# A change to a kernel

A Trainium2 kernel in raw Bass. Each change is traced through the code before it is run; then its result is given, and at the end why.

## The inputs

The reference program's inputs, by name, type and shape:

~~~text
x: float32 [4, 256, 64, 64]
L0_conv_wb: float32 [32, 512]
L0_conv_bb: float32 [32]
L0_conv_wc: float32 [32, 512]
L0_conv_bc: float32 [32]
L0_conv_wd: float32 [256, 512]
L0_conv_bd: float32 [256]
L0_conv_alpha: float32 []
L1_conv_w3: float32 [256, 1, 3, 3]
L1_conv_b3: float32 [256]
L1_conv_w5: float32 [256, 1, 5, 5]
L1_conv_b5: float32 [256]
L1_conv_w7: float32 [256, 1, 7, 7]
L1_conv_b7: float32 [256]
L1_conv_w_pw: float32 [256, 768]
L1_conv_b_pw: float32 [256]
L1_conv_w_a1: float32 [64, 256]
L1_conv_b_a1: float32 [64]
L1_conv_w_a2: float32 [3, 64]
L1_conv_b_a2: float32 [3]
~~~

## The kernel

This version passes the check below. Parts that the changes do not touch are left out, as marked.

~~~python
from contextlib import ExitStack
import numpy as np
import concourse.bass as bass
from concourse import mybir
F32, F16 = mybir.dt.float32, mybir.dt.float16
ALU = mybir.AluOpType
ACT = mybir.ActivationFunctionType
X, XY = mybir.AxisListType.X, mybir.AxisListType.XY
B, C, H, W = 4, 256, 64, 64
N = H * W
P = 128
CT = C // P
C8 = C // 8
KT = 2 * CT
GN_GROUP = 8
CHUNK = 512
NCH = N // CHUNK
KEYT = N // P
NB = CHUNK // P
ROWS = CHUNK // W
GC, WIN, TO = 8, 16, 10
TAPS = 7
NT = -(-H // TO)
# ... lines 24 to 27 left out
GN_MAX = 182.0
XS = 16.0
WS = 2048.0
MAXROW = 32768.0
QK_TOP = 4096.0
P_TOP = 512.0
DV_SHIFT = 2.0 ** -8
DV_SCALE = XS * WS * DV_SHIFT
KW = 256.0
EPS = 1e-5
def build(nc, x, wall, w7, wpw, wa1, wa2, cols, rows, consts, out):
    ctx = ExitStack()
    with ctx:
        def sb(name, shape, dt=F32):
            return ctx.enter_context(nc.sbuf_tensor(name, shape, dt))
        def sem(name):
            return ctx.enter_context(nc.semaphore(name))
        x1w = nc.dram_tensor("x1w", [B, C, WIN, NT, W], F32)
# ... lines 46 to 54 stand in the diff
        wh = sb("wh", [P, KT, C + 2 * C8], F16)
        wl = sb("wl", [P, KT, C + 2 * C8], F16)
        w7s = sb("w7s", [P, CT, 3, 49])
        wpws = sb("wpws", [P, 3 * CT, C])
        wa1s = sb("wa1s", [P, CT, 64])
        wa2s = sb("wa2s", [64, 3])
        col = sb("col", [P, 12])
        row = sb("row", [P, 64 + 3 + 1 + 49])
        BD, BPW, DWB, BBC, BA1 = 0, 2, 4, 10, 11
        bbrow, ba2r, alpha, cnt = row[:, 0:64], row[:, 64:67], row[:, 67:68], row[:, 68:117]
        small = sb("small", [P, 16])
        escale = sb("escale", [P, 1])
        lnp = sb("lnp", [P, 1])
        epst = sb("epst", [P, 1])
        qk_scale = sb("qk_scale", [64, 1])
# ... lines 70 to 76 stand in the diff
        hx = sb("hx", [P, CT, ROWS + 2, W])
        gcur = sb("gcur", [P, CT, 2])
        pairs = [sb(f"pairs_{o}", [P, CT, (ROWS + 1) * W]) for o in ("sum", "max")]
        threes = [sb(f"threes_{o}", [P, CT, ROWS, W + 2]) for o in ("sum", "max")]
        pooled = [sb(f"pooled_{o}", [P, CT, CHUNK]) for o in ("sum", "max")]
        cath = sb("cath", [P, KT, N], F16)
        catl = sb("catl", [P, KT, N], F16)
        vh = sb("vh", [P, KEYT, C + 2], F16)
        vl = sb("vl", [P, KEYT, C], F16)
        bq = sb("bq", [P, N], F16)
        ck = sb("ck", [P, N], F16)
        qk32 = sb("qk32", [64, CHUNK])
# ... lines 89 to 93 left out
        NW = C + 2 * C8
        wraw = flatp[:, 0:KT * NW].rearrange("p (k n) -> p k n", k=KT)
        wabs = flatp[:, KT * NW:2 * KT * NW].rearrange("p (k n) -> p k n", k=KT)
        wtot = flatp[:, 2 * KT * NW:(2 * KT + 1) * NW]
        wscale = flatp[:, (2 * KT + 1) * NW:(2 * KT + 2) * NW]
        mx = sb("mx", [P, NB, NCH])
# ... lines 100 to 116 stand in the diff
        tmpw = sb("tmpw", [P, CT, 3, 49])
        uker = sb("uker", [P, CT, ULEN], F16)
        svec = sb("svec", [P, CT, 4])
        hbc = sb("hbc", [64, P])
        vker = flatp[:, 0:NG * SEG * 16 // 2].bitcast(F16)\
            .rearrange("p (g q j) -> p g q j", g=NG, q=SEG)
        sin = sb("sin", [P, NG, 2])
# ... lines 124 to 133 stand in the diff
        s_setp = sem("setup_product_ready")
        s_seta = sem("setup_activation_ready")
# ... lines 136 to 142 stand in the diff
        s_gcur = sem("pool_scalars_copied")
        s_pool = sem("pool_chain")
        s_cat = sem("pooled_rows_ready")
        s_qkps = sem("query_key_product_ready")
        s_qk32 = sem("query_key_scaled")
        s_qkh = sem("query_key_high_ready")
        s_qk = sem("query_key_low_ready")
        s_vps = sem("value_product_ready")
        s_vhi = sem("value_high_ready")
        s_vlo = sem("value_low_ready")
# ... lines 153 to 166 left out
        s_xr = sem("residual_loaded")
# ... lines 168 to 172 left out
        s_l1p = sem("layer1_product_ready")
# ... lines 174 to 187 left out
        ts, ds = bass.ts, bass.ds
        def part(eng):
            eng.sem_inc(s_part, 1)
        def chain(eng, s, start, parted=False):
            def link(ins):
                link.count += 1
                ins.then_inc(s, 1)
                eng.wait_ge(s, start + link.count)
                if parted:
                    part(eng)
# ... lines 198 to 203 stand in the diff
                   if max(ROWS * g, TO * t - 3) < min(ROWS * g + ROWS, TO * t - 3 + WIN)] for g in range(NCH)]
        stores = [CT * sum(len(p) for p in pieces[:g]) for g in range(NCH + 1)]
        U_LOADS = WIN + 2
        Y_STORES = NT
        SP_STORES = 4
# ... lines 209 to 215 stand in the diff
            three = threes[kind]
            inner = three[:, :, :, 1:W + 1]
            link(eng.tensor_tensor(two, hx[:, :, 0:n - 1, :], hx[:, :, 1:n, :], op))
            if first:
                link(eng.tensor_copy(inner[:, :, 0, :], two[:, :, 0, :]))
            if last:
                link(eng.tensor_copy(inner[:, :, ROWS - 1, :], two[:, :, n - 2, :]))
            link(eng.tensor_tensor(inner[:, :, first:first + n - 2, :], two[:, :, 0:n - 2, :], hx[:, :, 2:n, :], op))
            link(eng.tensor_tensor(cols2, three[:, :, :, 0:W + 1], three[:, :, :, 1:W + 2], op))
            ins = eng.tensor_tensor(pooled[kind][:].rearrange("p t (r w) -> p t r w", w=W),
                                    cols2[:, :, :, 0:W], three[:, :, :, 2:W + 2], op)
            if kind == 0:
                link(ins)
            return ins
        def store_y(eng, b, gi, u, some, s_stored):
            eng.wait_ge(s_y, 2 + b * NG + gi + 1)
            for t in some:
                m = min(TO, H - TO * t)
                eng.dma_start(bass.AP(out.tensor, b * (C * N) + gi * (GC * N) + t * TO * W,
                                      [[W, m], [N, GC], [1, W]]),
                              yo[0:m * GC, u, t, :]).then_inc(s_stored[u], 16)
        @block.vector
        def _(dve):
# ... lines 239 to 241 left out
            V.memset(epst[:], EPS).then_inc(s_xfree, 2)
            V.memset(m2[:], 0.0).then_inc(s_vlo, 4)
# ... lines 244 to 246 left out
            link(V.memset(zeros, 0.0))
            hops["zeros"] = link.count
            link(V.memset(ones[:], 1.0))
# ... lines 250 to 319 stand in the diff
                dve.wait_ge(s_cat, n)
# ... lines 321 to 337 stand in the diff
            def max_pass(b):
                with dve.Fori(0, NB) as nb:
                    for c in range(NCH):
                        max_step(b * N // 16 + nb * NCH + c, mx[:, nb, c:c + 1], c % 2)
            def max_finish(r):
                dve.wait_ge(s_mfree, 2 + MAXSTEPS * (r + 1))
                dve.wait_ge(s_mrow, r)
                V.tensor_reduce(nmax[:], mx[:], X, ALU.max, negate=True).then_inc(s_mchain, 1)
                dve.wait_ge(s_mchain, 2 * r + 1)
                V.tensor_scalar(m2[:, :, 0], nmax[:], 1.0 / MAXROW, None, ALU.mult).then_inc(s_mchain, 1)
# ... lines 348 to 350 left out
            def low_part(s, i):
                dve.wait_ge(s_exp, s + 1)
                V.tensor_tensor(pl[i], p32[i], ph[i], ALU.subtract).then_inc(s_lo, 1)
            def finish(b, g, r):
                dve.wait_ge(s_xr, 16 * (r + 1))
                for t in range(CT):
                    V.tensor_scalar(xin[:, 0, t, :], xin[:, 0, t, :], gnp[:, b, t, 2:3], gnp[:, b, t, 3:4],
                                    ALU.mult, ALU.add).then_inc(s_xk, 1)
                dve.wait_ge(s_xk, CT * (r + 1))
                for t in range(CT):
                    dve.wait_ge(s_turn, CT * r + t + 1)
                    V.scalar_tensor_tensor(x1c[:, t, :], aux[t][:], vdesc[:, t:t + 1], xin[:, 0, t, :],
                                           ALU.mult, ALU.add).then_inc(s_x1, 1)
# ... lines 364 to 370 stand in the diff
            def group(b, g, with_finish, with_next, pool_next):
                r = b * NCH + g
                s0 = r * KEYT
# ... lines 374 to 408 left out
            def layer1(b):
                link = chain(dve, s_l1, b * N_L1)
                T, S, M, A, SUB = V.tensor_tensor, V.scalar_tensor_tensor, ALU.mult, ALU.add, ALU.subtract
# ... lines 412 to 499 left out
            def convolution(b, with_max):
# ... lines 501 to 505 left out
                def prepare(gi, u, loads):
# ... lines 507 to 514 left out
                    V.tensor_tensor(tmat[:, u], vker[:, gi, :, 0:TO].unsqueeze(3).broadcast_to([P, SEG, TO, GC]),
                                    maskc[:].unsqueeze(1).unsqueeze(1).broadcast_to([P, SEG, TO, GC]),
                                    ALU.mult).then_inc(s_tm, 1)
                    dve.wait_ge(s_xgh, n + 1)
                    V.tensor_tensor(xgl[:, u], xg[:], xgh[:, u], ALU.subtract).then_inc(s_xgl, 1)
# ... lines 520 to 527 left out
                    prepare(h * 2 + 2, 0, h + 2)
                    maxima(h * 2 + 1, 1)
# ... lines 530 to 541 stand in the diff
                features(b + 1)
                convolution(b, True)
            attention(B - 1, False)
            layer1(B - 1)
            convolution(B - 1, False)
# ... lines 547 to 566 stand in the diff
                A(ph[i], sT[i % 2][:], ACT.Exp, bias=lnp[:], scale=escale[:])
                A(p32[i], sT[i % 2][:], ACT.Exp, bias=lnp[:], scale=escale[:]).then_inc(s_exp, 1)
            def store_rows(r, g):
                act.wait_ge(s_mrow, r + 1)
                A(bq[96:98, ts(g, CHUNK)], aux[0][96:98, :], ACT.Copy).then_inc(s_rows, 1)
# ... lines 572 to 594 left out
            def layer1(b):
# ... lines 596 to 604 left out
                for t in range(CT):
                    ins = A(uk[:, t, 0:TAPS], wk[:, t, :].rearrange("p (d e) -> p d e", e=7), ACT.Copy)
# ... lines 607 to 612 left out
            def evacuate(b, gi, h, u):
# ... lines 614 to 617 left out
                A(yo[:, u], acc[u][0:MO, 0:NT * W].rearrange("p (t w) -> p t w", w=W), ACT.Identity,
                  bias=sout[:, gi, 1:2], scale=sout[:, gi, 0:1]).then_inc(s_y, 1)
            def convolution(b):
# ... lines 621 to 623 left out
                with act.Fori(0, NG // 2 - 1) as h:
                    for u in range(2):
                        evacuate(b, h * 2 + u, h, u)
# ... lines 627 to 636 stand in the diff
                layer1(b)
                features(b + 1)
                convolution(b)
            attention(B - 1)
# ... lines 641 to 643 left out
        def _(pe):
            MM = nc.tensor.matmul
            NW = C + 2 * C8
            def product3(out_ap, stat, mov, start, stop):
                terms = [(s, m) for sh, sl, mh, ml in zip(*stat, *mov) for s, m in ((sh, mh), (sh, ml), (sl, mh))]
# ... lines 649 to 661 stand in the diff
                             ([cath[:, k, cs] for k in ks], [catl[:, k, cs] for k in ks]), True, True)\
                        .then_inc(s_qkps, 1)
                    for u in range(4):
                        pe.wait_ge(s_vlo, b * KEYT + j * 4 + u + 1)
                        tc = ts(j * 4 + u, P)
                        product3(bank[1 + u][:, 0:C], ([cath[:, k, tc] for k in ks], [catl[:, k, tc] for k in ks]),
                                 ([wh[:, k, 0:C] for k in ks], [wl[:, k, 0:C] for k in ks]), True, True)\
                            .then_inc(s_vps, 1)
            def max_block(n, q, k, e):
                pe.wait_ge(s_mfree, n + 1)
                MM(aux[e][:], bq[0:96, q], ck[0:96, k], start=True, stop=True).then_inc(s_mps, 1)
# ... lines 673 to 676 left out
            def turn_maxima(r):
                pe.wait_ge(s_m2, r + 1)
                for nb in range(NB):
                    ins = MM(aux[0][96:98, nb * P:(nb + 1) * P], m2[:, nb, :], identh[:], start=True, stop=True)
# ... lines 681 to 683 left out
            def group(b, g, with_finish, with_next, first_group):
                r = b * NCH + g
                s0 = r * KEYT
                def step(i, u, first, last, maxima):
# ... lines 688 to 699 left out
                    for nb in range(NB):
# ... lines 701 to 709 left out
                        ins = MM(acc[nb][:, 0:C + 1], pl[u][:, q], vh[:, t, 0:C + 1], start=False, stop=stop)
# ... lines 711 to 731 left out
            def turn_sums(r, groups):
                pe.wait_ge(s_on, NB * (r + 1))
                pe.wait_ge(s_mfree, 2 + MAXSTEPS * groups)
# ... lines 735 to 741 stand in the diff
                turn_maxima(b * NCH)
                pe.wait_ge(s_vlo, 4 + KEYT * (b + 1))
# ... lines 744 to 751 left out
                turn_sums(b * NCH + NCH - 1, b * NCH + NCH)
            def layer1(b):
# ... lines 754 to 760 stand in the diff
                        k, t = i // CT, i % CT
                        ins = MM(tiny[:, 8 + o:9 + o], wpws[:, i, o * P:(o + 1) * P],
                                 l1[:, 24 + t * 3 + k:25 + t * 3 + k], start=(i == 0), stop=(i == 3 * CT - 1))
                ins.then_inc(s_l1p, 1)
                pe.wait_ge(s_l1, c0 + hops["g"])
                for o in range(CT):
                    ins = MM(tiny[0:64, 16:17], wa1s[:, o, :], l1[:, 30 + o:31 + o], start=(o == 0), stop=(o == CT - 1))
                ins.then_inc(s_l1p, 1)
                pe.wait_ge(s_l1, c0 + hops["hbc"])
                MM(tiny[:, 24:27], hbc[:], wa2s[:], start=True, stop=True).then_inc(s_l1p, 1)
            def convolve(b, gi, u):
# ... lines 772 to 778 left out
                for d in order:
                    lo, hi = max(0, 3 - d), W - max(0, d - 3)
                    for i, (q, xp) in enumerate(((d, xgh), (d, xgl), (TAPS + d, xgh))):
                        ins = MM(out3[:, :, lo:hi], tmat[:, u, q].rearrange("p m c -> p (m c)"),
                                 xp[:, u, :, lo + d - 3:hi + d - 3],
                                 start=(d == 3 and i == 0), stop=(d == 6 and i == 2))
                ins.then_inc(s_cv, 1)
            def convolution(b, with_max):
                if with_max:
                    pe.wait_ge(s_qk, NCH * (b + 2))
                    pe.wait_ge(s_x1, CT * NCH * (b + 1))
                pe.wait_ge(s_vlo, 4 + KEYT * (b + 1 + with_max))
                part(pe)
                with pe.Fori(0, NB) as nb, pe.Fori(0, NCH // 2) as h:
                    for u in range(2):
                        gi = nb * NCH + h * 2 + u
# ... lines 795 to 800 stand in the diff
            ins.then_inc(s_setp, 1)
            pe.wait_ge(s_set, hops["wtot"])
# ... lines 803 to 813 stand in the diff
                attention(b)
                layer1(b)
                features(b + 1)
# ... lines 817 to 819 left out
            convolution(B - 1, False)
        @block.gpsimd
        def _(pool):
            G = nc.gpsimd
# ... lines 824 to 830 stand in the diff
                    G.tensor_scalar(rowsx, rowsx, gcur[:, t, 0:1], gcur[:, t, 1:2], ALU.mult, ALU.add)\
# ... lines 832 to 838 stand in the diff
                    link(G.tensor_copy(dst_h, pooled[kind][:]))
                    return G.tensor_tensor(dst_l, pooled[kind][:], dst_h, ALU.subtract)
                link(split(0))
                pool.wait_ge(s_maxp, n + 1)
                part(pool)
                split(1).then_inc(s_cat, 1)
                pool.wait_ge(s_cat, n + 1)
                part(pool)
# ... lines 847 to 853 stand in the diff
                    pools(b, q, 0, 0)
# ... lines 855 to 862 stand in the diff
                        store_y(pool, b, h * 2 + u, u, range(SP_STORES, Y_STORES), s_outp)
            with pool.Fori(1, B) as b:
                pool.wait_ge(s_vps, b * KEYT)
                part(pool)
                image(b)
                stores_of(b - 1)
# ... lines 869 to 884 stand in the diff
                    for win, a, z in ((0, 0, 3), (NT - 1, low, WIN)):
                        sp.dma_start(bass.AP(x1w, b * (NT * C * WIN * W) + (t * P * WIN * NT + a * NT + win) * W,
                                             [[WIN * NT * W, P], [NT * W, z - a], [1, W]]),
# ... lines 888 to 898 stand in the diff
                    k = a + 3 - TO * t
                    for ct in range(CT):
                        sp.dma_start(bass.AP(x1w, b * (NT * C * WIN * W) + (ct * P * WIN * NT + k * NT + t) * W,
                                             [[WIN * NT * W, P], [NT * W, z - a], [1, W]]),
                                     x1c[:, ct, (a - ROWS * g) * W:(z - ROWS * g) * W]).then_inc(s_x1o, 16)
                sp.wait_ge(s_x1o, 16 * (stores[NCH] * b + stores[g + 1]))
                part(sp)
            def attention(b, pool_next):
                for g in range(NCH):
# ... lines 908 to 911 left out
                    sp.dma_start(xin[:, 0], xv[b, :, :, ts(g, CHUNK)]).then_inc(s_xr, 16)
# ... lines 913 to 935 left out
            def window_load(b, gi, u):
                sp.dma_start(xw[:, u], bass.AP(x1w, b * (NT * C * WIN * W) + gi * (GC * WIN * NT * W),
                                               [[NT * W, P], [W, NT], [1, W]])).then_inc(s_xw[u], 16)
            def convolution(b):
                def next_load(gi, u):
                    sp.wait_ge(s_xg, b * NG + gi + 1)
# ... lines 942 to 945 left out
                with sp.Fori(0, NG // 2 - 2) as h:
                    for u in range(2):
                        next_load(h * 2 + u + 1, 1 - u)
                        store_y(sp, b, h * 2 + u, u, range(SP_STORES), s_out)
# ... lines 950 to 958 stand in the diff
                convolution(b)
            attention(B - 1, False)
            layer1(B - 1)
            convolution(B - 1)
            for u in range(2):
                sp.wait_ge(s_out[u], 16 * SP_STORES * B * NG // 2)
                sp.wait_ge(s_outp[u], 16 * POOL_STORES * B * NG // 2)
# ... lines 966 to 985 left out
    count = ((W - shift)[:, None] * (H - shift)[None]).reshape(1, 49)
    consts = np.concatenate([np.eye(P), groups, inside, of_channel], axis=1).astype(np.float32)
    w7 = np.stack([kernel7(a[f"L1_conv_w{k}"]) for k in (3, 5, 7)], axis=1)
    dwb = np.stack([vec(a[f"L1_conv_b{k}"]) for k in (3, 5, 7)], axis=2).reshape(P, 6)
    cols = np.concatenate([vec(a["L0_conv_bd"]), vec(a["L1_conv_b_pw"]), dwb,
                           vec(np.concatenate([a["L0_conv_bb"], a["L0_conv_bc"]])), vec(a["L1_conv_b_a1"])], axis=1)
    row = np.concatenate([a["L0_conv_bb"], a["L0_conv_bc"], a["L1_conv_b_a2"], a["L0_conv_alpha"].reshape(1),
                          count.astype(np.float32)[0]])
    arrays = {
        "x": a["x"].reshape(B, C, N),
        "wall": tiles(np.concatenate([a["L0_conv_wd"], a["L0_conv_wb"], a["L0_conv_wc"]]).T),
        "w7": tiles(w7.reshape(C, -1)).reshape(P, CT, 3, 49),
        "wpw": tiles(a["L1_conv_w_pw"].T),
        "wa1": tiles(a["L1_conv_w_a1"].T),
# ... lines 1000 to 1012 left out
~~~

## The check

Each version is built for the chip and then run in the instruction-level simulator with its race detector on. The run must end, and the outputs must be finite and agree with the reference within bounds. A version can fail by a data race, a semaphore race, a deadlock, NaN or inf, wrong values, a read of memory that it has not written, or a refusal by the build. The simulator fills memory that was never written with NaN and refuses most reads of bytes that still belong to an earlier tile.

## Change 1, to the kernel above

~~~diff
--- before.py
+++ after.py
@@ -46,9 +46,9 @@
         kern = nc.dram_tensor("kern", [C, ULEN], F16)
         scal_in = nc.dram_tensor("scal_in", [B, GC, NG, 2], F32)
         scal_out = nc.dram_tensor("scal_out", [B, GC, NG, 2], F32)
-        ident = sb("ident", [P, P])
-        gmat = sb("gmat", [P, P])
-        cst = sb("cst", [P, NT + GC])
+        cst_all = sb("cst_all", [P, 2 * P + NT + GC])
+        ident, gmat = cst_all[:, 0:P], cst_all[:, P:2 * P]
+        cst = cst_all[:, 2 * P:]
         identh = sb("identh", [P, P], F16)
         maskc = sb("maskc", [P, GC], F16)
         ones = sb("ones", [P, P])
@@ -70,7 +70,7 @@
         qk_bias = sb("qk_bias", [64, 1])
         vdesc = sb("vdesc", [P, CT])
         xin = sb("xin", [P, 2, CT, CHUNK])
-        st0 = sb("st0", [P, B * CT, NCH, 6])
+        st0 = sb("st0", [P, B, NCH, CT, 6])
         me0 = sb("me0", [P, B * CT, 2])
         gn0 = sb("gn0", [P, 8, B * CT])
         gnp = sb("gnp", [P, B, CT, 4])
@@ -100,17 +100,21 @@
         nmax = sb("nmax", [P, NB])
         m2 = sb("m2", [P, NB, 2], F16)
         rden = sb("rden", [P, NB])
-        onorm = sb("onorm", [P, NB, C])
-        x1c = sb("x1c", [P, CT, CHUNK])
+        obuf = sb("obuf", [P, NB * C + CT * CHUNK])
+        onorm = obuf[:, 0:NB * C].rearrange("p (a b) -> p a b", b=C)
+        x1c = obuf[:, NB * C:].rearrange("p (t n) -> p t n", n=CHUNK)
+        halo = CT * (ROWS + 2) * W
+        zeros = obuf[:, 0:NB * C + CT * CHUNK - halo]
+        hxs = [hx, obuf[:, NB * C + CT * CHUNK - halo:].rearrange("p (t r w) -> p t r w", t=CT, w=W)]
         xw = xin[:, 0].rearrange("p t n -> p (t n)")[:, 0:2 * NT * W].rearrange("p (u t w) -> p u t w", u=2, w=W)
-        xgh, xgl = (onorm[:].rearrange("p a b -> p (a b)")[:, i * NT * W:(i + 1) * NT * W].bitcast(F16)
+        xgh, xgl = (onorm.rearrange("p a b -> p (a b)")[:, i * NT * W:(i + 1) * NT * W].bitcast(F16)
                     .rearrange("p (u t w) -> p u t w", u=2, w=W) for i in range(2))
         xg = x1c[:, 0, 0:NT * W].rearrange("p (t w) -> p t w", w=W)
         yo = xin[0:MO, 1].rearrange("p t n -> p (t n)")[:, 0:2 * NT * W].rearrange("p (u t w) -> p u t w", u=2, w=W)
         st1 = sb("st1", [P, CT, NCH, 6])
         rsum = sb("rsum", [P, CT, H])
         edge = sb("edge", [P, CT, H, 6])
-        acol = onorm[:].rearrange("p a b -> p (a b)")[:, 0:CT * 7 * H].rearrange("p (t d h) -> p t d h", t=CT, d=7)
+        acol = onorm.rearrange("p a b -> p (a b)")[:, 0:CT * 7 * H].rearrange("p (t d h) -> p t d h", t=CT, d=7)
         wsum = sb("wsum", [P, CT, 7, 7])
         l1 = sb("l1", [P, 64])
         wk = sb("wk", [P, CT, 49])
@@ -124,10 +128,11 @@
         sout = sb("sout", [MO, NG, 2])
         mrow = sb("mrow", [P, NG, NT])
         tmat = sb("tmat", [P, 2, SEG, TO, GC], F16)
-        zeros = onorm[:].rearrange("p a b -> p (a b)")
         bank = [ctx.enter_context(nc.psum_tensor(f"bank{i}", [P, CHUNK], F32)) for i in range(8)]
         acc, sT, aux, tiny = bank[0:4], bank[4:6], bank[6:8], bank[5]
         s_load = sem("constants_loaded")
+        s_wload = sem("projection_weights_loaded")
+        s_lload = sem("layer1_weights_loaded")
         s_part = sem("waits_parted")
         s_zero = sem("scratch_pads_zeroed")
         s_set = sem("setup_chain")
@@ -136,7 +141,9 @@
         s_xin = [sem("stat_chunk_loaded_even"), sem("stat_chunk_loaded_odd")]
         s_xfree = sem("stat_chunk_free")
         s_poolset = sem("pool_setup")
-        s_hx = sem("halo_rows_loaded")
+        s_hx = [sem("halo_rows_loaded"), sem("halo_rows_loaded_odd")]
+        s_high = sem("first_pools_high_ready")
+        s_maxlow = sem("first_pools_max_low_ready")
         s_norm = sem("halo_rows_normalised")
         s_maxp = sem("pooled_maxima_ready")
         s_maxc = sem("pooled_maxima_chain")
@@ -198,6 +205,7 @@
             link.count = 0
             return link
         N_SUM, N_MAX = 7, 3
+        N_SUM0 = 4
         N_L1 = 60
         hops = {}
         pieces = [[(t, max(ROWS * g, TO * t - 3), min(ROWS * g + ROWS, TO * t - 3 + WIN)) for t in range(NT)
@@ -209,7 +217,16 @@
         POOL_STORES = Y_STORES - SP_STORES
         MAXSTEPS = NB * NCH
         xv = x.rearrange("b (t p) n -> b p t n", p=P)
-        def windows(link, eng, op, kind, first, last):
+        def first_image(eng, body):
+            body(0, 0, 1, 0)
+            with eng.Fori(0, NCH // 2 - 1) as h:
+                body(h, 1, 0, 0)
+                body(h + 1, 0, 0, 0)
+            body(NCH // 2 - 1, 1, 0, 1)
+        def stat_chunk(pair, odd, image):
+            k = (B - 1) * odd + image - 1
+            return k % 2, (B - 1) * pair + k // 2 + 1 + NCH // 2, 2 * (B - 1) * pair + k + 1 + NCH
+        def windows(link, eng, op, kind, first, last, hx=hx):
             n = ROWS + 2 - first - last
             two = pairs[kind][:, :, 0:(n - 1) * W].rearrange("p t (r w) -> p t r w", w=W)
             cols2 = pairs[kind][:, :, 0:ROWS * (W + 1)].rearrange("p t (r w) -> p t r w", w=W + 1)
@@ -250,70 +267,82 @@
             link(V.memset(threes[1][:], -3.0e38))
             link(V.memset(ck[96:98, :], MAXROW))
             link(V.memset(vh[:, :, C:C + 1], 1.0))
-            dve.wait_ge(s_load, 16 * 10)
-            link(V.tensor_copy(identh[:], ident[:]))
-            link(V.tensor_copy(maskc[:], cst[:, NT:NT + GC]))
-            link(V.scalar_tensor_tensor(wabs, wraw, -1.0, wraw, ALU.mult, ALU.max))
-            hops["wabs"] = link.count
+            def image_statistics(b0, b1):
+                for b in range(b0, b1):
+                    for t in range(CT):
+                        link(V.bn_aggr(me0[:, b * CT + t, :], st0[:, b, :, t, :]))
+                some = slice(b0 * CT, b1 * CT)
+                link(V.tensor_tensor(gn0[:, 0, some], me0[:, some, 0], me0[:, some, 0], ALU.mult))
+                link(V.tensor_tensor(me0[:, some, 1], me0[:, some, 1], gn0[:, 0, some], ALU.add))
+                hops["me0", b0] = link.count
+            def image_scalars(b0, b1, turn):
+                some = slice(b0 * CT, b1 * CT)
+                gsum = tiny[:, 0:2 * B * CT].rearrange("p (i v) -> p i v", v=2)
+                link(V.tensor_copy(gn0[:, 1, some], gsum[:, some, 0]))
+                link(V.tensor_tensor(gn0[:, 2, some], gn0[:, 1, some], gn0[:, 1, some], ALU.mult))
+                link(V.tensor_tensor(gn0[:, 3, some], gsum[:, some, 1], gn0[:, 2, some], ALU.subtract))
+                hops["var0", b0] = link.count
+                dve.wait_ge(s_seta, turn)
+                link(V.reciprocal(gn0[:, 5, some], gn0[:, 4, some]))
+                r0, mean0 = gn0[:, 5, some], gn0[:, 1, some]
+                flat = gnp[:].rearrange("p b t v -> p (b t) v")[:, some]
+                link(V.tensor_scalar(flat[:, :, 0], r0, XS, None, ALU.mult))
+                link(V.scalar_tensor_tensor(flat[:, :, 1], mean0, -XS, r0, ALU.mult, ALU.mult))
+                hops["gnp", b0] = link.count
+                link(V.tensor_scalar(flat[:, :, 2], r0, small[:, 8:9], 1.0, ALU.mult, ALU.add))
+                link(V.scalar_tensor_tensor(gn0[:, 6, some], mean0, small[:, 8:9], r0, ALU.mult, ALU.mult))
+                for t in range(CT):
+                    link(V.tensor_scalar(gnp[:, b0:b1, t, 3],
+                                         gn0[:, 6, some].rearrange("p (b t) -> p t b", t=CT)[:, t, :],
+                                         -1.0, small[:, 9 + t:10 + t], ALU.mult, ALU.add))
+            with dve.Fori(0, NCH // 2) as h:
+                for u in range(2):
+                    dve.wait_ge(s_xin[u], 16 * (h + 1))
+                    for t in range(CT):
+                        ins = V.bn_stats(st0[:, 0, h * 2 + u, t, :], xin[:, u, t, :])
+                    ins.then_inc(s_xfree, 1)
+            dve.wait_ge(s_xfree, 2 + NCH)
+            dve.wait_ge(s_load, 16 * 3)
+            link(V.tensor_scalar(small[:, 8:9], alpha, -1.0, 1.0, ALU.mult, ALU.add))
+            link(V.tensor_scalar(small[:, 9:11], col[:, BD:BD + CT], alpha, None, ALU.mult))
+            image_statistics(0, 1)
             dve.wait_ge(s_setp, 1)
-            link(V.tensor_scalar(wtot[:], bank[0][:, 0:C + 2 * C8], 1e-30, None, ALU.max))
-            hops["wtot"] = link.count
-            for i in range(2):
-                span = wtot[:, C + i * C8:C + (i + 1) * C8]
-                link(V.tensor_reduce(small[:, i:i + 1], span, X, ALU.max))
-                link(V.tensor_scalar(span, span, 0.0, small[:, i:i + 1], ALU.mult, ALU.add))
-                link(V.tensor_reduce(small[:, 2 + i:3 + i], bbrow[:, i * C8:(i + 1) * C8], X, ALU.max,
-                                     apply_absolute_value=True))
-                link(V.scalar_tensor_tensor(small[:, 4 + i:5 + i], small[:, i:i + 1], GN_MAX,
-                                            small[:, 2 + i:3 + i], ALU.mult, ALU.add))
-                link(V.reciprocal(small[:, 6 + i:7 + i], small[:, 4 + i:5 + i]))
-                q = slice(i * C8, (i + 1) * C8)
-                link(V.scalar_tensor_tensor(qk_scale[q], small[q, i:i + 1], QK_TOP / (XS * WS),
-                                            small[q, 6 + i:7 + i], ALU.mult, ALU.mult))
-                link(V.scalar_tensor_tensor(qk_bias[q], col[q, BBC:BBC + 1], QK_TOP,
-                                            small[q, 6 + i:7 + i], ALU.mult, ALU.mult))
-            link(V.scalar_tensor_tensor(escale[:], small[:, 4:5], QK_TOP ** -2, small[:, 5:6], ALU.mult, ALU.mult))
-            link(V.reciprocal(wscale[:], wtot[:]))
-            for k in range(KT):
-                link(V.scalar_tensor_tensor(wabs[:, k, :], wraw[:, k, :], WS / 9.0 if k < CT else WS,
-                                            wscale[:], ALU.mult, ALU.mult))
-            link(V.tensor_copy(wh[:], wabs))
-            link(V.tensor_tensor(wl[:], wabs, wh[:], ALU.subtract))
-            dve.wait_ge(s_setp, 2)
-            link(V.tensor_scalar(vdesc[:], bank[1][:, 0:CT], alpha, 1.0 / DV_SCALE, ALU.mult, ALU.mult))
-            with dve.Fori(0, B) as b:
-                with dve.Fori(0, NCH // 2) as h:
-                    for u in range(2):
-                        dve.wait_ge(s_xin[u], 16 * (b * (NCH // 2) + h + 1))
-                        for t in range(CT):
-                            ins = V.bn_stats(st0[:, b * CT + t, h * 2 + u, :], xin[:, u, t, :])
-                        ins.then_inc(s_xfree, 1)
-            dve.wait_ge(s_xfree, 2 + B * NCH)
-            for i in range(B * CT):
-                link(V.bn_aggr(me0[:, i, :], st0[:, i, :, :]))
-            link(V.tensor_tensor(gn0[:, 0, :], me0[:, :, 0], me0[:, :, 0], ALU.mult))
-            link(V.tensor_tensor(me0[:, :, 1], me0[:, :, 1], gn0[:, 0, :], ALU.add))
-            hops["me0"] = link.count
-            dve.wait_ge(s_setp, 3)
-            gsum = tiny[:, 0:2 * B * CT].rearrange("p (i v) -> p i v", v=2)
-            link(V.tensor_copy(gn0[:, 1, :], gsum[:, :, 0]))
-            link(V.tensor_tensor(gn0[:, 2, :], gn0[:, 1, :], gn0[:, 1, :], ALU.mult))
-            link(V.tensor_tensor(gn0[:, 3, :], gsum[:, :, 1], gn0[:, 2, :], ALU.subtract))
-            hops["var0"] = link.count
-            dve.wait_ge(s_seta, 1)
-            link(V.reciprocal(gn0[:, 5, :], gn0[:, 4, :]))
-            r0, mean0 = gn0[:, 5, :], gn0[:, 1, :]
-            flat = gnp[:].rearrange("p b t v -> p (b t) v")
-            link(V.tensor_scalar(flat[:, :, 0], r0, XS, None, ALU.mult))
-            link(V.scalar_tensor_tensor(flat[:, :, 1], mean0, -XS, r0, ALU.mult, ALU.mult))
-            link(V.tensor_scalar(small[:, 8:9], alpha, -1.0, 1.0, ALU.mult, ALU.add))
-            link(V.tensor_scalar(flat[:, :, 2], r0, small[:, 8:9], 1.0, ALU.mult, ALU.add))
-            link(V.scalar_tensor_tensor(gn0[:, 6, :], mean0, small[:, 8:9], r0, ALU.mult, ALU.mult))
-            link(V.tensor_scalar(small[:, 9:11], col[:, BD:BD + CT], alpha, None, ALU.mult))
-            for t in range(CT):
-                link(V.tensor_scalar(gnp[:, :, t, 3], gn0[:, 6, :].rearrange("p (b t) -> p t b", t=CT)[:, t, :],
-                                     -1.0, small[:, 9 + t:10 + t], ALU.mult, ALU.add))
-            hops["gnp"] = link.count
+            image_scalars(0, 1, 1)
+            def set_up_weights():
+                dve.wait_ge(s_wload, 16)
+                link(V.tensor_copy(identh[:], ident))
+                link(V.tensor_copy(maskc[:], cst[:, NT:NT + GC]))
+                link(V.scalar_tensor_tensor(wabs, wraw, -1.0, wraw, ALU.mult, ALU.max))
+                hops["wabs"] = link.count
+                dve.wait_ge(s_setp, 2)
+                link(V.tensor_scalar(wtot, bank[0][:, 0:C + 2 * C8], 1e-30, None, ALU.max))
+                hops["wtot"] = link.count
+                for i in range(2):
+                    span = wtot[:, C + i * C8:C + (i + 1) * C8]
+                    link(V.tensor_reduce(small[:, i:i + 1], span, X, ALU.max))
+                    link(V.tensor_scalar(span, span, 0.0, small[:, i:i + 1], ALU.mult, ALU.add))
+                    link(V.tensor_reduce(small[:, 2 + i:3 + i], bbrow[:, i * C8:(i + 1) * C8], X, ALU.max,
+                                         apply_absolute_value=True))
+                    link(V.scalar_tensor_tensor(small[:, 4 + i:5 + i], small[:, i:i + 1], GN_MAX,
+                                                small[:, 2 + i:3 + i], ALU.mult, ALU.add))
+                    link(V.reciprocal(small[:, 6 + i:7 + i], small[:, 4 + i:5 + i]))
+                    q = slice(i * C8, (i + 1) * C8)
+                    link(V.scalar_tensor_tensor(qk_scale[q], small[q, i:i + 1], QK_TOP / (XS * WS),
+                                                small[q, 6 + i:7 + i], ALU.mult, ALU.mult))
+                    link(V.scalar_tensor_tensor(qk_bias[q], col[q, BBC:BBC + 1], QK_TOP,
+                                                small[q, 6 + i:7 + i], ALU.mult, ALU.mult))
+                link(V.scalar_tensor_tensor(escale[:], small[:, 4:5], QK_TOP ** -2, small[:, 5:6],
+                                            ALU.mult, ALU.mult))
+                link(V.reciprocal(wscale, wtot))
+                for k in range(KT):
+                    link(V.scalar_tensor_tensor(wabs[:, k, :], wraw[:, k, :], WS / 9.0 if k < CT else WS,
+                                                wscale, ALU.mult, ALU.mult))
+                link(V.tensor_copy(wh[:], wabs))
+                link(V.tensor_tensor(wl[:], wabs, wh[:], ALU.subtract))
+                hops["weights"] = link.count
+                dve.wait_ge(s_setp, 3)
+                link(V.tensor_scalar(vdesc[:], bank[1][:, 0:CT], alpha, 1.0 / DV_SCALE, ALU.mult, ALU.mult))
+                hops["vdesc"] = link.count
             def pool_maxima(b, q, first, last):
                 n = b * NCH + q
                 dve.wait_ge(s_norm, CT * (n + 1))
@@ -321,17 +350,41 @@
                 link = chain(dve, s_maxc, n * N_MAX + 2 * b + (0 if first else 1))
                 windows(link, V, ALU.max, 1, first, last).then_inc(s_maxp, 1)
                 assert link.count == N_MAX + first + last, link.count
+            def feature_chunk(b, j):
+                dve.wait_ge(s_qkh, b * NCH + j + 1)
+                V.tensor_tensor(bq[32:64, ts(j, CHUNK)], qk32[0:32], bq[0:32, ts(j, CHUNK)], ALU.subtract)
+                V.tensor_tensor(ck[64:96, ts(j, CHUNK)], qk32[32:64], ck[32:64, ts(j, CHUNK)],
+                                ALU.subtract).then_inc(s_qk, 1)
+                for u in range(4):
+                    dve.wait_ge(s_vhi, b * KEYT + j * 4 + u + 1)
+                    V.scalar_tensor_tensor(vl[:, j * 4 + u, :], bank[1 + u][:, 0:C], DV_SHIFT,
+                                           vh[:, j * 4 + u, 0:C], ALU.mult, ALU.subtract)\
+                        .then_inc(s_vlo, 1)
             def features(b):
                 with dve.Fori(0, NCH) as j:
-                    dve.wait_ge(s_qkh, b * NCH + j + 1)
-                    V.tensor_tensor(bq[32:64, ts(j, CHUNK)], qk32[0:32], bq[0:32, ts(j, CHUNK)], ALU.subtract)
-                    V.tensor_tensor(ck[64:96, ts(j, CHUNK)], qk32[32:64], ck[32:64, ts(j, CHUNK)],
-                                    ALU.subtract).then_inc(s_qk, 1)
-                    for u in range(4):
-                        dve.wait_ge(s_vhi, b * KEYT + j * 4 + u + 1)
-                        V.scalar_tensor_tensor(vl[:, j * 4 + u, :], bank[1 + u][:, 0:C], DV_SHIFT,
-                                               vh[:, j * 4 + u, 0:C], ALU.mult, ALU.subtract)\
-                            .then_inc(s_vlo, 1)
+                    feature_chunk(b, j)
+            def first_chunk(pair, odd, first, last):
+                q = pair * 2 + odd
+                dve.wait_ge(s_norm, CT * (q + 1))
+                if not first:
+                    dve.wait_ge(s_high, 2 * q)
+                    dve.wait_ge(s_maxlow, q)
+                windows(chain(dve, s_maxc, q * N_MAX + 1 - first), V, ALU.max, 1, first, last, hxs[odd])\
+                    .then_inc(s_maxp, 1)
+                if not first:
+                    feature_chunk(0, q - 1)
+                for image in range(1, B):
+                    u, loads, _ = stat_chunk(pair, odd, image)
+                    dve.wait_ge(s_xin[u], 16 * loads)
+                    for t in range(CT):
+                        ins = V.bn_stats(st0[:, image, q, t, :], xin[:, u, t, :])
+                    ins.then_inc(s_xfree, 1)
+                dve.wait_ge(s_maxp, q + 1)
+                dve.wait_ge(s_high, 2 * q + 1)
+                V.tensor_tensor(catl[:, CT:KT, ts(q, CHUNK)], pooled[1][:], cath[:, CT:KT, ts(q, CHUNK)],
+                                ALU.subtract).then_inc(s_maxlow, 1)
+                if first:
+                    set_up_weights()
             def max_step(n, dst, e):
                 dve.wait_ge(s_mps, n + 1)
                 V.tensor_reduce(dst, aux[e][:], X, ALU.max).then_inc(s_mfree, 1)
@@ -364,7 +417,7 @@
                 dve.wait_ge(s_x1, CT * (r + 1))
                 for t in range(CT):
                     V.bn_stats(st1[:, t, g, :], x1c[:, t, :])
-                rows4 = x1c[:].rearrange("p t (r w) -> p t r w", w=W)
+                rows4 = x1c.rearrange("p t (r w) -> p t r w", w=W)
                 V.tensor_reduce(rsum[:, :, ds(g * ROWS, ROWS)], rows4, X, ALU.add)
                 V.tensor_copy(edge[:, :, ds(g * ROWS, ROWS), 0:3], rows4[:, :, :, 0:3])
                 V.tensor_copy(edge[:, :, ds(g * ROWS, ROWS), 3:6], rows4[:, :, :, W - 3:W]).then_inc(s_x1st, 1)
@@ -530,12 +583,14 @@
                 prepare(NG - 1, 1, NG // 2)
                 maxima(NG - 2, 0)
                 maxima(NG - 1, 1)
-            pool_maxima(0, 0, 1, 0)
-            with dve.Fori(1, NCH - 1) as q:
-                pool_maxima(0, q, 0, 0)
-            pool_maxima(0, NCH - 1, 0, 1)
-            features(0)
+            first_image(dve, first_chunk)
+            feature_chunk(0, NCH - 1)
+            dve.wait_ge(s_xfree, 2 + B * NCH)
+            image_statistics(1, B)
             max_pass(0)
+            dve.wait_ge(s_setp, 4)
+            image_scalars(1, B, 2)
+            dve.wait_ge(s_lload, 16 * 4)
             with dve.Fori(0, B - 1) as b:
                 attention(b, True)
                 layer1(b)
@@ -547,20 +602,39 @@
         @block.scalar
         def _(act):
             A = nc.scalar.activation
+            def feature_chunk(b, j):
+                cs = ts(j, CHUNK)
+                act.wait_ge(s_qkps, b * NCH + j + 1)
+                act.wait_ge(s_qk, b * NCH + j)
+                A(qk32[:], bank[0][0:64, :], ACT.Identity, bias=qk_bias[:], scale=qk_scale[:]).then_inc(s_qk32, 1)
+                act.wait_ge(s_qk32, b * NCH + j + 1)
+                A(bq[0:32, cs], qk32[0:32], ACT.Copy)
+                A(bq[64:96, cs], qk32[0:32], ACT.Copy)
+                A(ck[0:32, cs], qk32[32:64], ACT.Copy)
+                A(ck[32:64, cs], qk32[32:64], ACT.Copy).then_inc(s_qkh, 1)
+                for u in range(4):
+                    act.wait_ge(s_vps, b * KEYT + j * 4 + u + 1)
+                    A(vh[:, j * 4 + u, 0:C], bank[1 + u][:, 0:C], ACT.Copy, scale=DV_SHIFT).then_inc(s_vhi, 1)
             def features(b):
                 with act.Fori(0, NCH) as j:
-                    cs = ts(j, CHUNK)
-                    act.wait_ge(s_qkps, b * NCH + j + 1)
-                    act.wait_ge(s_qk, b * NCH + j)
-                    A(qk32[:], bank[0][0:64, :], ACT.Identity, bias=qk_bias[:], scale=qk_scale[:]).then_inc(s_qk32, 1)
-                    act.wait_ge(s_qk32, b * NCH + j + 1)
-                    A(bq[0:32, cs], qk32[0:32], ACT.Copy)
-                    A(bq[64:96, cs], qk32[0:32], ACT.Copy)
-                    A(ck[0:32, cs], qk32[32:64], ACT.Copy)
-                    A(ck[32:64, cs], qk32[32:64], ACT.Copy).then_inc(s_qkh, 1)
-                    for u in range(4):
-                        act.wait_ge(s_vps, b * KEYT + j * 4 + u + 1)
-                        A(vh[:, j * 4 + u, 0:C], bank[1 + u][:, 0:C], ACT.Copy, scale=DV_SHIFT).then_inc(s_vhi, 1)
+                    feature_chunk(b, j)
+            def normalise(pair, odd, first, last):
+                act.wait_ge(s_hx[odd], 16 * CT * (pair + 1))
+                for t in range(CT):
+                    rowsx = hxs[odd][:, t, 0:ROWS + 2 - first - last, :]
+                    A(rowsx, rowsx, ACT.Identity, bias=gnp[:, 0, t, 1:2], scale=gnp[:, 0, t, 0:1]).then_inc(s_norm, 1)
+            def first_chunk(pair, odd, first, last):
+                q = pair * 2 + odd
+                if first:
+                    normalise(0, 0, 1, 0)
+                if not last:
+                    normalise(pair + odd, 1 - odd, 0, 0)
+                if not first:
+                    feature_chunk(0, q - 1)
+                act.wait_ge(s_maxp, q + 1)
+                A(cath[:, CT:KT, ts(q, CHUNK)], pooled[1][:], ACT.Copy).then_inc(s_high, 1)
+                act.wait_ge(s_pool, N_SUM0 * (q + 1) + 1 + last)
+                A(cath[:, 0:CT, ts(q, CHUNK)], pooled[0][:], ACT.Copy).then_inc(s_high, 1)
             def exp_step(s, i):
                 act.wait_ge(s_st, s + 1)
                 act.wait_ge(s_pv, s + 1)
@@ -627,10 +701,15 @@
                         high_part(b, h * 2 + u + 2, u)
                 for u in range(2):
                     evacuate(b, NG - 2 + u, NG // 2 - 1, u)
-            act.wait_ge(s_set, hops["var0"])
-            A(gn0[:, 4, :], gn0[:, 3, :], ACT.Sqrt, bias=epst[:]).then_inc(s_seta, 1)
-            act.wait_ge(s_set, hops["gnp"])
-            features(0)
+            def deviations(b0, b1):
+                act.wait_ge(s_set, hops["var0", b0])
+                some = slice(b0 * CT, b1 * CT)
+                A(gn0[:, 4, some], gn0[:, 3, some], ACT.Sqrt, bias=epst[:]).then_inc(s_seta, 1)
+            deviations(0, 1)
+            act.wait_ge(s_set, hops["gnp", 0])
+            first_image(act, first_chunk)
+            feature_chunk(0, NCH - 1)
+            deviations(1, B)
             act.wait_ge(s_zero, 16 * 4 * B)
             with act.Fori(0, B - 1) as b:
                 attention(b)
@@ -649,13 +728,15 @@
                 for i, (s, m) in enumerate(terms):
                     ins = MM(out_ap, s, m, start=start and i == 0, stop=stop and i == len(terms) - 1)
                 return ins
-            def features(b):
+            def features(b, first=False):
                 pe.wait_ge(s_on, NB * NCH * b)
                 pe.wait_ge(s_exp, NCH * KEYT * b)
                 part(pe)
                 with pe.Fori(0, NCH) as j:
                     cs = ts(j, CHUNK)
                     pe.wait_ge(s_cat, b * NCH + j + 1)
+                    if first:
+                        pe.wait_ge(s_maxlow, j + 1)
                     pe.wait_ge(s_qk32, b * NCH + j)
                     ks = range(KT)
                     product3(bank[0][0:64, :], ([wh[:, k, C:NW] for k in ks], [wl[:, k, C:NW] for k in ks]),
@@ -735,7 +816,7 @@
                 for t in range(CT):
                     for nb in range(NB):
                         ins = nc.tensor.transpose(aux[t][:, nb * P:(nb + 1) * P], onorm[:, nb, t * P:(t + 1) * P],
-                                                  ident[:])
+                                                  ident)
                     ins.then_inc(s_turn, 1)
             def attention(b):
                 pe.wait_ge(s_mfree, 2 + MAXSTEPS * (b * NCH + 1))
@@ -754,7 +835,7 @@
                 c0 = b * N_L1
                 pe.wait_ge(s_exp, NCH * KEYT * (b + 1))
                 pe.wait_ge(s_l1, c0 + hops["me"])
-                MM(tiny[:, 0:4], gmat[:], l1[:, 0:4], start=True, stop=True).then_inc(s_l1p, 1)
+                MM(tiny[:, 0:4], gmat, l1[:, 0:4], start=True, stop=True).then_inc(s_l1p, 1)
                 pe.wait_ge(s_l1, c0 + hops["mean_k"])
                 for o in range(CT):
                     for i in range(3 * CT):
@@ -795,6 +876,11 @@
                         if with_max:
                             max_block((b + 1) * NCH * MAXSTEPS + gi, ts(nb, P), ts(h * 2 + u, CHUNK), u)
                         convolve(b, gi, u)
+            def group_means(b0, b1):
+                pe.wait_ge(s_set, hops["me0", b0])
+                MM(tiny[:, 2 * b0 * CT:2 * b1 * CT], gmat, me0[:, b0 * CT:b1 * CT].rearrange("p i v -> p (i v)"),
+                   start=True, stop=True).then_inc(s_setp, 1)
+            group_means(0, 1)
             pe.wait_ge(s_set, hops["wabs"])
             for k in range(KT):
                 ins = MM(bank[0][:, 0:NW], ones[:], wabs[:, k, :], start=(k == 0), stop=(k == KT - 1))
@@ -803,11 +889,9 @@
             for t in range(CT):
                 ins = MM(bank[1][:, t:t + 1], wtot[0:1, t * P:(t + 1) * P], ones[0:1, 0:1], start=True, stop=True)
             ins.then_inc(s_setp, 1)
-            pe.wait_ge(s_set, hops["me0"])
-            MM(tiny[:, 0:2 * B * CT], gmat[:], me0[:].rearrange("p i v -> p (i v)"), start=True, stop=True)\
-                .then_inc(s_setp, 1)
-            pe.wait_ge(s_set, hops["gnp"])
-            features(0)
+            pe.wait_ge(s_set, hops["vdesc"])
+            features(0, True)
+            group_means(1, B)
             pe.wait_ge(s_qk, NCH)
             max_pass(0)
             with pe.Fori(0, B - 1) as b:
@@ -824,7 +908,7 @@
             def pools(b, q, first, last):
                 n = b * NCH + q
                 nrow = ROWS + 2 - first - last
-                pool.wait_ge(s_hx, 16 * CT * (n + 1))
+                pool.wait_ge(s_hx[0], 16 * CT * (n + 1 - NCH // 2))
                 part(pool)
                 for t in range(CT):
                     rowsx = hx[:, t, 0:nrow, :]
@@ -832,7 +916,8 @@
                         .then_inc(s_norm, 1)
                 pool.wait_ge(s_norm, CT * (n + 1))
                 part(pool)
-                link = chain(pool, s_pool, n * N_SUM + 2 * b + (0 if first else 1), parted=True)
+                link = chain(pool, s_pool, NCH * N_SUM0 + (n - NCH) * N_SUM + 2 * b + (0 if first else 1),
+                             parted=True)
                 windows(link, G, ALU.add, 0, first, last)
                 def split(kind):
                     dst_h, dst_l = (c[:, kind * CT:(kind + 1) * CT, ts(q, CHUNK)] for c in (cath, catl))
@@ -847,7 +932,7 @@
                 assert link.count == N_SUM + first + last, link.count
             def image(b):
                 G.tensor_copy(gcur[:], gnp[:, b, :, 0:2]).then_inc(s_gcur, 1)
-                pool.wait_ge(s_gcur, b + 1)
+                pool.wait_ge(s_gcur, b)
                 part(pool)
                 pools(b, 0, 1, 0)
                 with pool.Fori(1, NCH - 1) as q:
@@ -855,8 +940,20 @@
                 pools(b, NCH - 1, 0, 1)
             G.memset(threes[0][:], 0.0).then_inc(s_poolset, 1)
             pool.wait_ge(s_poolset, 1)
-            pool.wait_ge(s_set, hops["gnp"])
-            image(0)
+            def first_chunk(pair, odd, first, last):
+                q = pair * 2 + odd
+                pool.wait_ge(s_norm, CT * (q + 1))
+                part(pool)
+                windows(chain(pool, s_pool, q * N_SUM0 + 1 - first, parted=True), G, ALU.add, 0, first, last,
+                        hxs[odd])
+                pool.wait_ge(s_high, 2 * q + 2)
+                part(pool)
+                G.tensor_tensor(catl[:, 0:CT, ts(q, CHUNK)], pooled[0][:], cath[:, 0:CT, ts(q, CHUNK)],
+                                ALU.subtract).then_inc(s_cat, 1)
+                pool.wait_ge(s_cat, q + 1)
+                part(pool)
+            first_image(pool, first_chunk)
+            pool.wait_ge(s_set, hops["gnp", 1])
             def stores_of(b):
                 with pool.Fori(0, NG // 2) as h:
                     for u in range(2):
@@ -869,16 +966,40 @@
             stores_of(B - 1)
         @block.sync
         def _(sp):
-            for dst, src in ((ident[:], consts[:, 0:P]), (gmat[:], consts[:, P:2 * P]), (cst[:], consts[:, 2 * P:]),
-                             (wraw, wall), (w7s[:], w7), (wpws[:], wpw), (wa1s[:], wa1), (wa2s[:], wa2),
-                             (col[:], cols), (row[:], rows)):
+            with sp.Fori(0, NCH // 2) as h:
+                for u in range(2):
+                    sp.wait_ge(s_xfree, h * 2 + u + 1)
+                    sp.dma_start(xin[:, u], xv[0, :, :, ts(h * 2 + u, CHUNK)]).then_inc(s_xin[u], 16)
+            sp.dma_start(cst_all[:], consts).then_inc(s_load, 16)
+            for dst, src in ((col[:], cols), (row[:], rows)):
                 sp.dma_start(dst, src).then_inc(s_load, 16)
-            with sp.Fori(0, B) as b:
-                with sp.Fori(0, NCH // 2) as h:
-                    for u in range(2):
-                        sp.wait_ge(s_xfree, b * NCH + h * 2 + u + 1)
-                        sp.dma_start(xin[:, u], xv[b, :, :, ts(h * 2 + u, CHUNK)]).then_inc(s_xin[u], 16)
-            sp.wait_ge(s_set, hops["zeros"])
+            def halo_rows(b, q, hx, s_loaded):
+                r0 = max(0, ROWS * q - 1) if isinstance(q, int) else ROWS * q - 1
+                n = ROWS + 1 if isinstance(q, int) and q in (0, NCH - 1) else ROWS + 2
+                for t in range(CT):
+                    sp.dma_start(hx[:, t, 0:n, :].rearrange("p r w -> p (r w)"),
+                                 xv[b, :, t, ds(r0 * W, n * W)]).then_inc(s_loaded, 16)
+            halo_rows(0, 0, hxs[0], s_hx[0])
+            halo_rows(0, 1, hxs[1], s_hx[1])
+            sp.dma_start(wraw, wall).then_inc(s_wload, 16)
+            def first_chunk(pair, odd):
+                q = pair * 2 + odd
+                for image in range(1, B):
+                    u, _, chunks = stat_chunk(pair, odd, image)
+                    sp.wait_ge(s_xfree, chunks)
+                    sp.dma_start(xin[:, u], xv[image, :, :, ts(q, CHUNK)]).then_inc(s_xin[u], 16)
+                sp.wait_ge(s_cat, q + 1)
+                sp.wait_ge(s_maxp, q + 1)
+                if isinstance(q, int) and q + 2 >= NCH:
+                    return
+                halo_rows(0, q + 2, hxs[odd], s_hx[odd])
+            with sp.Fori(0, NCH // 2 - 2) as h:
+                first_chunk(h, 0)
+                first_chunk(h, 1)
+            for q in range(NCH - 4, NCH):
+                first_chunk(q // 2, q % 2)
+            for dst, src in ((w7s[:], w7), (wpws[:], wpw), (wa1s[:], wa1), (wa2s[:], wa2)):
+                sp.dma_start(dst, src).then_inc(s_lload, 16)
             low = H + 3 - (NT - 1) * TO
             with sp.Fori(0, B) as b:
                 for t in range(CT):
@@ -888,11 +1009,7 @@
                                      zeros[:, 0:(z - a) * W]).then_inc(s_zero, 16)
             def halo_load(b, q):
                 sp.wait_ge(s_cat, b * NCH + q)
-                r0 = max(0, ROWS * q - 1) if isinstance(q, int) else ROWS * q - 1
-                n = ROWS + 1 if isinstance(q, int) and q in (0, NCH - 1) else ROWS + 2
-                for t in range(CT):
-                    sp.dma_start(hx[:, t, 0:n, :].rearrange("p r w -> p (r w)"),
-                                 xv[b, :, t, ds(r0 * W, n * W)]).then_inc(s_hx, 16)
+                halo_rows(b, q, hx, s_hx[0])
             def store_x1(b, g):
                 sp.wait_ge(s_x1, (b * NCH + g + 1) * CT)
                 for t, a, z in pieces[g]:
@@ -950,9 +1067,8 @@
                 next_load(NG - 3, 1)
                 for gi in range(NG - 4, NG):
                     store_y(sp, b, gi, gi % 2, range(SP_STORES), s_out)
-            for q in range(NCH):
-                halo_load(0, q)
             sp.wait_ge(s_zero, 16 * 4 * B)
+            sp.wait_ge(s_xfree, 2 + B * NCH)
             with sp.Fori(0, B - 1) as b:
                 attention(b, True)
                 layer1(b)
~~~

### Trace

1. The diff, hunk by hunk.
 - `cst_all` holds `ident`, `gmat`, `cst`. `st0` becomes `[P, B, NCH, CT, 6]`. `obuf` holds `onorm`, `x1c`, `zeros` and a second halo buffer `hxs[1]`.
 - New semaphores: `s_wload`, `s_lload`, a second `s_hx`, `s_high`, `s_maxlow`. New helpers: `first_image`, `stat_chunk`, `N_SUM0`, `windows(..., hx=hx)`.
 - DVE: image 0 statistics first, weight setup inside chunk 0, statistics of images 1..3 spread over image 0's chunks.
 - ACT: normalises the halo rows of image 0 and makes the high halves. PE: `group_means` twice, `s_maxlow` wait. Pool: sums and their low halves only in image 0.
 - SP: new load order; the wait on `hops["zeros"]` goes.

2. `obuf` layout. It has 4*256+2*512 = 2048 floats; `halo` = 2*10*64 = 1280. So `zeros` is 0:768, `hxs[1]` 768:2048, `onorm` 0:1024, `x1c` 1024:2048. The pad stores need (16-7)*64 = 576 columns, within 768. The memset of `zeros` and the early DMA into `hxs[1]` are disjoint. Total space does not grow.

3. Is `zeros` written before SP stores it, with its wait removed? DVE links that memset and waits on it before any window; SP waits `s_maxp` >= 8 in its last `first_chunk` before the stores. Ordered.

4. Do `onorm` and `x1c` overwrite `hxs[1]` while it is read? Its last readers are pool and DVE windows of q=7. SP waits `s_cat` and `s_maxp` of 8 before the zero stores, and ACT waits `s_zero` 256 (16 DMAs of 16). `x1c` is written by DVE itself in `finish`, long after PE's features needed `s_cat` 8. Ordered.

5. Chunk order. `first_image` gives q = 0; then (h,1),(h+1,0) for h=0..2: 1,2,3,4,5,6; then 7. SP runs two trips of two (0..3), then 4..7 in Python. The same eight.

6. `stat_chunk` numbers. Pair p, k=0..5: slots 0,1,0,1,0,1; loads 3p+5,5,6,6,7,7; the next pair starts at 3p+8. Image 0 used four loads per slot, so the first is 5. SP waits 6p+k+9: global chunk m=8+6p+k waits m+1, and `s_xfree` starts at 2, so chunk m-2 has been read. The last total is 34 = 2+B*NCH. These match.

7. Halo loads. `s_hx[odd]` gains 32 per chunk; ACT waits 32*(pair+1). SP reloads for q+2 only after `s_cat` and `s_maxp` of q+1, so both readers are done. Later images wait 32*(n+1-4): at n=8 that is the fifth load in `hxs[0]`, after q=0,2,4,6. Correct.

8. ACT calls `normalise(pair+odd, 1-odd, 0, 0)` even for q=7, which loads only 9 rows. Is row 9 unwritten? Chunk 5 filled all ten rows of `hxs[1]`, so row 9 is stale but finite, rescaled once more. `windows` with `last` uses n=9 and never reads it. Chunk 0 passes `first=1` and touches nine rows. Harmless.

9. Counts. Pool windows link 4+first+last: q=0 ends at 5, q=1 at 9, q=7 at 34. ACT waits 4(q+1)+1+last: 5, 9, 34. Image 1 starts at 32+0+2 = 34. `s_maxc`: 24+2 = 26, and image 1 starts at 24+2. `s_gcur` is first incremented for b=1 and waited at 1.

10. `pooled` reuse. DVE waits `s_high` 2q and its own `s_maxlow` q before rewriting `pooled[1]`; pool has waited `s_high` 2q+2 and `s_cat` q+1 before rewriting `pooled[0]`. PE reads after `s_cat` j+1 (covers both sum halves) and `s_maxlow` j+1 (covers both max halves, since DVE waited `s_high` 2q+1). Closed for q=0, a middle q and 7.

11. Deadlock? In body q, ACT normalises q+1, features q-1, then waits `s_maxp` q+1. DVE's windows(q) need only `s_norm`, `s_high` 2q, `s_maxlow` q. DVE then does feature q-1, which needs ACT and PE feature q-1; PE needs `s_cat` q and `s_maxlow` q, from earlier bodies. ACT's normalise(q+1) needs SP past first_chunk(q-1): `s_cat` q and statistic slots freed in DVE body q-1, whose inputs are body q-1 or older. PE's `s_vlo` wait 4j+u+1, with the initial 4, asks for chunk j-1. No cycle. At q=0 ACT takes chunks 0 and 1, both loaded up front, and `wraw` is already issued for `set_up_weights`.

12. Setup products: `s_setp` goes 1 (`group_means(0,1)`), 2 (wtot), 3 (bank 1), 4 (`group_means(1,B)`); DVE waits 1,2,3,4 in that order. PE begins features after `hops["vdesc"]`, so banks 0 and 1 are already read. `s_seta` turns 1 and 2 match.

13. `tiny` is bank 5, also `sT[1]`. Can score matmuls overwrite columns 4:16 before DVE reads them after `max_pass(0)`? Max steps use banks 6 and 7. PE's attention begins with `turn_maxima`, waiting `s_m2`, whose data DVE makes in `max_finish`, after `image_scalars(1, B, 2)`. Protected, also as to bank × quadrant collisions, which the Trainium skill's PSUM page says raise an error.

14. Weight loads: `s_load` 48 covers `cst_all`, `col`, `row`; `s_wload` covers `wraw`; `s_lload` 64 is waited by DVE before attention, and layer 1 operands reach PE through `s_l1`. Pool's `gcur` copy waits `hops["gnp", 1]`; images 1..3 columns 0 and 1 are written by then, and columns 2 and 3 are other bytes. ACT likewise reads only columns 0 and 1 of image 0.

15. Operand legality: `st0[:, b, :, t, :]` is now a strided `[P, 8, 6]` read by `bn_aggr`, partition in dim 0, an element pattern; the Trainium skill does not say that `bn_aggr` needs contiguity. All new two-input DVE operations start at partition 0. Pool touches no PSUM.

16. Weighing: no fault was followed to the end. The riskiest new access is the second halo buffer inside `obuf`; the SP waits on `s_cat` and `s_maxp` close it. Left-out lines with old names or hop keys, and the strided aggregate, remain as small risk. The forecast is a pass.

Verdict before the run: it passes the check (chance of passing: 82 in 100).

### Result

The version passed the check.

## Why change 1 passed

A near version failed with a data race:

~~~text
RaceCondition: Single-core race (core 0)
WRITE(xin) without proper synchronization with prior op READ(xin) which is DVE instruction #198, but this WRITE is only synchronized with DVE instructions through #197. The current op is SDMA packets on HWDGE queue of SP (qSPDynamicHW) engines 0,1,2,3,4,5,6,7,8,9,10,11,12,13,14,15 (#74 on engine 0).
Prior Instruction I-642 : DVE BNStats wait:S[stat_chunk_loaded_even]>=256 out=[dt.float32@st0_set+276:[[384, 128], [1, 6]]] in=[dt.float32@xin_set:[[2048, 128], [1, 512]]] 
[cut]
~~~

From that version to this one:

~~~diff
--- before.py
+++ after.py
@@ -1069,4 +1069,5 @@
                     store_y(sp, b, gi, gi % 2, range(SP_STORES), s_out)
             sp.wait_ge(s_zero, 16 * 4 * B)
+            sp.wait_ge(s_xfree, 2 + B * NCH)
             with sp.Fori(0, B - 1) as b:
                 attention(b, True)
~~~

The place where the near version broke is the reuse of `xin[:, 0]`. Statistic chunks of images 1 to 3 now pass through `xin` during image 0's feature phase, and attention then loads the residual there with `sp.dma_start(xin[:, 0], xv[b, :, :, ts(g, CHUNK)])`.

SP's last chunk wait is 6*3+5+9 = 32. `s_xfree` starts at 2, so 32 covers 30 of the 32 chunks. The even-slot chunk left over is pair 3, odd 1, image 2: k = 4, slot 0, load 16. Its wait value is 16*16 = 256, and its `st0` offset is 2*96 + 7*12 = 276. The message prints both numbers, so the read is pinned; the message gives the write only as a DMA of SP into `xin`, but load 16 is the last statistic load of slot 0, so the write comes after those loads, and the residual load is the first such write in the printed lines.

The waits on `s_cat` and `s_maxp` do not help: DVE runs the windows of chunk 7 before its statistics. The line `sp.wait_ge(s_xfree, 2 + B * NCH)`, 34, covers every chunk; it is the whole difference between the two versions.

The kernel before the change was safe because `halo_load(0, q)` waited on `s_cat`, which needed pool work behind `hops["gnp"]`, itself after `dve.wait_ge(s_xfree, 2 + B * NCH)`.

The deciding rule comes from the code and the message: a DMA may overwrite a buffer that another engine reads only after a wait that covers its last reader.

On a chip. No chip run of this version is shown, and a pass in the simulator leaves that open.

The trace in hindsight. The pass was reached by closing the halo buffer (steps 4 and 7), the `pooled` buffers (step 10) and the deadlock question (step 11), all of which recount correctly. The deciding place was missed. Step 6 counts the chunk waits and ends at "The last total is 34 = 2+B*NCH", but does not ask what SP loads into `xin` next, where its own wait reached only 32. Step 1 does not list the added SP wait, and step 16 ranks the second halo buffer as riskiest. Step 13 leans on left-out lines for `s_m2`, and step 14 on left-out lines of `layer1`, though PE's uses of `wpws`, `wa1s` and `wa2s` are printed. The result settles, for the simulator, the doubt over the strided `bn_aggr` read in step 15.

To carry over. When a streaming load loop is moved later and its buffer is then reused by another phase, check the first load of that phase against the last readers. When each load of a two-slot loop waits only for the chunk two before it, the loop's own waits leave its final two chunks uncovered.
